# A change to a kernel

A Trainium2 kernel in raw Bass. Each change is traced through the code before it is run; then its result is given, and at the end why.

## The inputs

From the reference program:

~~~python
kernel_name = 'mk_decoder_postln_d4_seqx_r8_01f4f5'
~~~

The reference program's inputs, by name, type and shape:

~~~text
x: float32 [16, 128, 128]
ctx_1024: float32 [16, 128, 128]
mask_BxS2_bk1: bool [16, 128]
mask_BxS2_bk0: bool [16, 128]
L0_attn_Wq: float32 [128, 1024]
L0_attn_bq: float32 [1024]
L0_attn_Wkv: float32 [128, 256]
L0_attn_bkv: float32 [256]
L0_attn_Wo: float32 [1024, 128]
L0_xattn_Wq: float32 [128, 128]
L0_xattn_bq: float32 [128]
L0_xattn_Wk: float32 [128, 128]
L0_xattn_bk: float32 [128]
L0_xattn_Wv: float32 [128, 128]
L0_xattn_bv: float32 [128]
L0_xattn_Wo: float32 [128, 128]
L0_xattn_bo: float32 [128]
L0_ffn_router_w: float32 [8, 128]
L0_ffn_gate_w: float32 [8, 128, 256]
L0_ffn_gate_b: float32 [8, 256]
L0_ffn_up_w: float32 [8, 128, 256]
L0_ffn_up_b: float32 [8, 256]
L0_ffn_down_w: float32 [8, 256, 128]
L0_ffn_down_b: float32 [8, 128]
L1_attn_qkv_w: float32 [128, 384]
L1_attn_qkv_b: float32 [384]
L1_attn_proj_w: float32 [128, 128]
L1_attn_proj_b: float32 [128]
L1_attn_rel_bias: float32 [127, 16]
L1_xattn_Wq: float32 [128, 128]
L1_xattn_bq: float32 [128]
L1_xattn_Wk: float32 [128, 128]
L1_xattn_bk: float32 [128]
L1_xattn_Wv: float32 [128, 128]
L1_xattn_bv: float32 [128]
L1_xattn_Wo: float32 [128, 128]
L1_xattn_bo: float32 [128]
L1_ffn_We: float32 [8, 128, 128]
L1_ffn_be: float32 [8, 128]
L1_ffn_Wg: float32 [128, 8]
L1_ffn_bg: float32 [8]
L2_attn_W_Q: float32 [128, 128]
L2_attn_W_K: float32 [128, 128]
L2_attn_W_V: float32 [128, 128]
L2_attn_W_O: float32 [128, 128]
L2_xattn_Wq: float32 [128, 1024]
L2_xattn_Wkv: float32 [128, 2048]
L2_xattn_Wo: float32 [1024, 128]
L2_xattn_bo: float32 [128]
L2_ffn_w_gate: float32 [384, 128]
L2_ffn_w_up: float32 [384, 128]
L2_ffn_w_down: float32 [128, 384]
L3_attn_Wq: float32 [128, 128]
L3_attn_Wk: float32 [128, 128]
L3_attn_Wv: float32 [128, 128]
L3_attn_Wo: float32 [128, 128]
L3_xattn_g1: float32 [128]
L3_xattn_b1: float32 [128]
L3_xattn_g2: float32 [128]
L3_xattn_b2: float32 [128]
L3_xattn_Wq: float32 [128, 1024]
L3_xattn_Wkv: float32 [128, 2048]
L3_xattn_Wout: float32 [1024, 128]
L3_ffn_ln_gamma: float32 [128]
L3_ffn_ln_beta: float32 [128]
L3_ffn_fc1_q: int32 [128, 512]
L3_ffn_fc1_scales: float32 [1, 512]
L3_ffn_fc1_bias: float32 [512]
L3_ffn_fc2_q: int32 [512, 128]
L3_ffn_fc2_scales: float32 [4, 128]
L3_ffn_fc2_bias: float32 [128]
~~~

## The kernel

This version passes the check below. Parts that the changes do not touch are left out, as marked.

~~~python
from contextlib import ExitStack
import numpy as np
import concourse.bass as bass
from concourse import mybir
F32 = mybir.dt.float32
BF16 = mybir.dt.bfloat16
I32 = mybir.dt.int32
U8 = mybir.dt.uint8
ALU = mybir.AluOpType
ACT = mybir.ActivationFunctionType
AX = mybir.AxisListType
B, S, D = 16, 128, 128
G = 16
# ... lines 14 to 19 left out
PB = 8
PT_RING = 5
WINDOW = 64
# ... lines 23 to 68 left out
REST = {
    "output": {"all": 3, "mqa": 2, "h64c": 1, "down": 5, "lin": 4},
    "stats": {"all": 3, "mqa": 2, "h64c": 1, "lin": 5, "h64m": 4, "down": 5},
    "normalise": {"all": 5, "mqa": 3, "h8": 4, "moe": 7, "h64c": 3, "ffn": 6, "down": 7, "lin": 7},
    "normalise_again": {"all": 6, "mqa": 5, "h8p": 7, "moe": 8, "h64m": 7, "ffn": 4},
    "turn": {"all": 6, "mqa": 5, "h8p": 7, "moe": 10, "h64c": 5, "h64m": 7, "down": 8, "lin": 9},
    "take": {"all": 6, "mqa": 5, "h8p": 7, "moe": 10, "h64c": 5, "h64m": 7, "ffn": 8, "down": 8, "lin": 9},
}
BANKS = {
    "mqa": {"scores": (0, 1, 2), "second": (4,), "values": (5,), "use": (6, 7)},
    "h8": {"scores": (0, 1, 2, 3), "second": (4, 5), "use": (6, 7), "values": (6, 7)},
    "h8p": {"scores": (0, 1, 2, 3), "second": (4, 5), "use": (6, 7), "values": (6, 7)},
    "h8r": {"scores": (0, 1, 2, 3), "second": (4, 5), "use": (6, 7), "values": (6, 7)},
    "moe": {"scores": (0, 1, 2, 3), "second": (4, 5), "use": (6, 7)},
    "lin": {"second": (4, 5), "use": (6, 7)},
    "h64c": {"scores": (0, 1, 2, 3), "second": (4,), "use": (6, 7), "values": (5,)},
    "h64m": {"scores": (0, 1, 2, 3), "second": (4,), "use": (6, 7), "values": (5,)},
    "ffn": {"scores": (0, 1, 2), "second": (3, 4), "use": (5, 6, 7)},
    "down": {"use": (6, 7)},
# ... lines 88 to 93 stand in the diff
    def __init__(self, name, kind, mask=None, ctx=False, bias=False, out_bias=False):
        self.name, self.kind, self.mask, self.ctx, self.bias, self.out_bias = name, kind, mask, ctx, bias, out_bias
LOOP_A = [
    Layer("L0_attn", "mqa", mask="causal"),
    Layer("L0_xattn", "h8", mask="causal", ctx=True, bias=True, out_bias=True),
    Layer("L0_ffn", "moe"),
    Layer("L1_attn", "h8p", mask="relpos", bias=True, out_bias=True),
    Layer("L1_xattn", "h8", ctx=True, bias=True, out_bias=True),
    Layer("L1_ffn", "lin"),
    Layer("L2_attn", "h8r", mask="causal"),
    Layer("L2_xattn", "h64c", ctx=True, out_bias=True),
]
LOOP_C = [
    Layer("L2_ffn", "down"),
    Layer("L3_attn", "h8r", mask="causal"),
    Layer("L3_xattn", "h64m", mask="keys"),
    Layer("L3_ffn", "ffn"),
]
class Plan:
    def __init__(self, layers):
        self.layers = layers
        self.steps = [(L, b) for L in range(len(layers)) for b in range(G)]
        self.before = {s: self.steps.index((L - 1, b)) for s, (L, b) in enumerate(self.steps) if L}
        self.units, self.first, self.last = [], [], []
        for s, (L, b) in enumerate(self.steps):
            self.first.append(len(self.units))
            self.units += [(s, i) for i in range(UNITS[layers[L].kind])]
            self.last.append(len(self.units) - 1)
# ... lines 122 to 126 left out
        self.masks, self.context = {}, {}
        for s, (L, b) in enumerate(self.steps):
            if self.kind(s) == "h64m" or self.kind(s) == "h64c" and b == 0:
                self.masks.setdefault(self.first[s] - 8, []).append(s)
            if self.kind(s) == "h64c":
                self.context.setdefault(self.first[s], []).append(s)
        self.early, self.after = {}, {}
        for s in range(len(self.steps)):
            for name, ahead, eng in EARLY_AHEAD if self.ahead(s) else EARLY[self.kind(s)]:
                made = self.last[self.before[s]] + self.later("take", self.before[s]) if s in self.before else -16
# ... lines 137 to 142 stand in the diff
                if name == "gateT":
                    self.choice.setdefault(at - 2, []).append(s)
            for what in self.rest(s):
                self.after.setdefault(self.last[s] + self.later(what, s), []).append((what, s))
        self.uses, claims = [], []
        for n in self.slots():
            for what, s in self.after.get(n, []):
                if what == "output" and self.kind(s) in PROJECTED or what == "turn":
                    self.uses.append((s, "y", "dve") if what == "output" else (s, "xT", "act"))
                    claims.append(("use", len(self.uses) - 1))
            claims += [("scores", m) for m in self.due["scores"].get(n, [])]
            claims += [("values", m) for m in self.due["values"].get(n, []) if self.closes(m)]
            claims += [("second", m) for m in self.due["second"].get(n, []) if self.kind(self.units[m][0]) != "h64c" or self.closes(m)]
            for s, name, eng in self.early.get(n, []):
                self.uses.append((s, name, eng))
                claims.append(("use", len(self.uses) - 1))
        self.at = {(s, name): u for u, (s, name, _) in enumerate(self.uses)}
        self.bank, self.prior = {}, {}
# ... lines 161 to 176 left out
    def placed(self, stage):
        slots, at, before = {}, -99, -99
        for m, (s, i) in enumerate(self.units):
# ... lines 180 to 182 left out
            now = max(m - LEAD[stage].get(kind, LEAD[stage]["all"]), at, before + 1)
            if stage == "scores" and kind in H8 + ("h64c", "h64m"):
                now = at if i % 2 else max(now, at + 1)
            now = max(now, self.when.get(m, now))
            self.when[m] = now
            slots.setdefault(now, []).append(m)
            at, before = now, at
        return slots
    def closes(self, m):
        s, i = self.units[m]
        return i % 4 == 3 if self.kind(s) in H8 + ("h64m",) else i % 2 == 1 if self.kind(s) == "h64c" else True
    def masked_by_dve(self, s):
# ... lines 195 to 200 stand in the diff
        return sum(self.kind(t) in SOFTMAX for t in range(s)) % n
    def layer(self, s):
        return self.layers[self.steps[s][0]]
    def kind(self, s):
        return self.layer(s).kind
    def next_kind(self, s):
        L = self.steps[s][0] + 1
        return self.layers[L].kind if L < len(self.layers) else None
    def affine_next(self, s):
        return self.next_kind(s) in ("h64m", "ffn")
    def rest(self, s):
        parts = ["output", "stats", "normalise"]
        if self.affine_next(s):
            parts.append("normalise_again")
# ... lines 215 to 234 left out
        return sum(self.kind(s) in STAGES[stage] for s, _ in self.units[:n + 1])
# ... lines 236 to 242 left out
        if self.kind(s) not in TURNED:
# ... lines 244 to 247 left out
def heads_view(ap, n):
    return ap.rearrange("p (n k) -> p n k", n=n)
# ... lines 250 to 257 left out
def quantised_ffn(sb, sem, w, w_in, dram, kept, scope, space, state, ident, neg_half, banks, wide, load_more, cols_of, halves=None):
# ... lines 259 to 265 left out
        return dve.tensor_reduce(to, of, axis=AX.X, op=ALU.max, apply_absolute_value=True)
# ... lines 267 to 308 left out
    CX, KV, stage, kept_halves, stored = halves
# ... lines 310 to 313 left out
    wide_full, wide_taken, fc_ready = sem("wide_full"), sem("wide_taken"), kept["fc_ready"]
# ... lines 315 to 328 left out
    def sync(sp):
        for layer in LOOP_C[1:]:
            sp.dma_start(w[layer.name][:, :], dram[layer.name]).then_inc(w_in[layer.name], 16)
# ... lines 332 to 341 left out
    def vector(dve):
        done = [5]
        def link(op):
            done[0] += 1
            op.then_inc(chain_dve, 1)
            dve.wait_ge(chain_dve, done[0])
        def scale(k):
            if k in BY_ROW:
                dve.wait_ge(top_spread, BY_ROW.index(k) + 1)
                of = top_col
            else:
                dve.wait_ge(max_all, BY_POOL.index(k) + 1)
                of = gmax[:, k:k + 1]
# ... lines 355 to 361 left out
        def row_max(k):
            dve.wait_ge(top_turned, BY_ROW.index(k) + 1)
# ... lines 364 to 451 left out
    def tensor(pe):
# ... lines 453 to 460 left out
        def spread_max(k):
            pe.wait_ge(max_part, k + 1)
            pe.transpose(top_row, pmax[:, k:k + 1], ident).then_inc(top_turned, 1)
            pe.wait_ge(top_ready, BY_ROW.index(k) + 1)
# ... lines 465 to 484 left out
        for u in range(4):
            pe.wait_ge(bank_taken, N_ALL - 6 + u)
            at = cols_of["L3_xattn"][("WqT", "WkT")[u // 2]][0]
# ... lines 488 to 514 left out
    def scalar(act):
        act.activation(warm[:, 0:1], neg_half[:, 0:1], ACT.Sigmoid)
        for u in range(N_W):
            act.wait_ge(bank_full, u + 1)
            act.activation(wt[:, 3 * u:3 * u + 3, :], heads_view(banks[u][:, 0:3 * P], 3), ACT.Copy).then_inc(bank_taken, 1)
        def turned_x(t):
            act.wait_ge(bank_full, x_at[t] + 1)
            act.activation(xqt[:, t * 512:(t + 1) * 512], banks[x_at[t] % 8][:, :], ACT.Copy).then_inc(bank_taken, 1)
        def hidden(k):
            act.wait_ge(bank_full, h_at(k) + 1)
            act.activation(quarter(k), banks[h_at(k) % 8][:, :], ACT.Copy).then_inc(bank_taken, 1)
# ... lines 526 to 550 left out
        for u in range(4):
            act.wait_ge(wide_full, u + 1)
            to = (wide_q, wide_k)[u // 2]
            act.activation(to[:, 4 * (u % 2):4 * (u % 2) + 4, :], heads_view(banks[u][:, :], 4), ACT.Copy, scale=0.125 if u < 2 else 1.0).then_inc(wide_taken, 1)
        act.wait_ge(w_in["L3_xattn"], 16)
        g, e = (w["L3_xattn"][:, c:c + 1] for c in (cols_of["L3_xattn"]["g1"][0], cols_of["L3_xattn"]["b1"][0]))
        for u in range(4, N_WIDE):
            act.wait_ge(wide_full, u + 1)
            act.activation(KV[:, 4 * (u - 4):4 * (u - 4) + 4, 0, :], heads_view(banks[u][:, :], 4), ACT.Identity, scale=g, bias=e).then_inc(wide_taken, 1)
        def halves_taken(low, high):
            for i in range(low, high):
# ... lines 562 to 565 left out
                act.activation(slots[slot_of(m)][:, part_i], half_bank(i)[:, :], ACT.Copy).then_inc(wide_taken, 1)
# ... lines 567 to 585 left out
def decoder_kernel(nc, dram, out, cols):
    ctx = ExitStack()
    with ctx:
# ... lines 589 to 592 left out
        def part(tensor, pack, name):
            a, n = cols[pack][name]
            return tensor[:, a:a + n]
        w_in = {k: sem(f"w_in_{k}") for k in cols}
        body_names = ["x_out",
# ... lines 598 to 601 left out
                      "scores_ready", "negmax_ready", "moved", "exp_done", "rsum_ready", "norm_done",
                      "second_ready", "pt_act", "pt_dve", "values_ready", "out_taken", "sums_taken", "divided",
                      "silu_done", "gate_done", "acc_done", "acc_start", "scaled", "summed",
                      "resid_ready",
                      "logits_ready", "route_exp", "route_ready",
                      "var_ready", "rstd_ready", "x_ready", "stat2_ready", "rstd2_ready", "norm2_ready",
                      "chain_dve", "chain_pool", "keymask_ready",
                      "ctx_stats", "ctx_rstd", "ctx_norm"]
        sems = {n: sem("body_" + n) for n in body_names}
        nums = sorted(x.num for x in sems.values())
        assert nums == list(range(nums[0], nums[-1] + 1))
        body_range = range(nums[0], nums[-1] + 1)
        banks = [ctx.enter_context(nc.psum_tensor(f"bank{i}", [P, 512], F32)) for i in range(8)]
        const = sb("const", [P, sum(n for _, n in cols["const"].values())])
        ident = part(const, "const", "ident")
# ... lines 617 to 621 left out
        neg_half = sb("neg_half", [P, G])
        ones = sb("ones", [P, 32])
        kept = {"wq": sb("wq", [P, 9, D]), "wr": sb("wr", [P, 9, D])}
        for name, n in (("bmax", 36), ("bscale", 36), ("binv", 36), ("xmax", B)):
            kept[name] = sb(name, [P, n])
        for name in ("chain", "wq_ready", "state_max", "fc_ready"):
            kept[name] = sem("b_" + name)
# ... lines 629 to 631 left out
        CX = first_pack[:, 0:G * D].rearrange("p (g d) -> p g d", g=G)
# ... lines 633 to 638 left out
        def load_given(sp, name, to):
            of = dram[name][0:1]
            if name == "mask_bk1":
                sp.dma_start(to[:, :], of.rearrange("a (g k) -> k (a g)", k=S), allow_slow_non_contiguous=True).then_inc(given_in[name], 16)
                return
            of = of.rearrange("a n -> (a n)").partition_broadcast(P) if name[:4] == "mask" else of.rearrange("a p n -> p (a n)")
            sp.dma_start(to[:, :, :].rearrange("p a n -> p (a n)"), of).then_inc(given_in[name], 16)
        near_in = sem("near_in")
        keys_in, values_in = ([sem(f"{n}_in{k}") for k in range(2)] for n in ("keys", "values"))
        qkv_in, bias_in, table_in, tables_ready, ones_ready = (sem(n) for n in ("qkv_in", "bias_in", "table_in", "tables_ready", "ones_ready"))
        def load_first(sp, w, given, near):
            first = LOOP_A[0].name
# ... lines 651 to 655 left out
            sp.dma_start(w[first][:, 0:a + n], dram[first][:, 0:a + n]).then_inc(qkv_in, 16)
            sp.dma_start(w[first][:, o:z + m], dram[first][:, o:z + m]).then_inc(bias_in, 16)
            sp.dma_start(const[:, e:], dram["const"][:, e:]).then_inc(table_in, 16)
            sp.dma_start(const[:, 0:e], dram["const"][:, 0:e]).then_inc(w_in["const"], 16)
            sp.dma_start(w[first][:, a + n:o], dram[first][:, a + n:o]).then_inc(w_in[first], 16)
# ... lines 661 to 664 left out
            for layer in LOOP_A[1:]:
                if layer.kind == "h64c":
                    a, n = cols[layer.name]["Wo"]
                    sp.dma_start(w[layer.name][:, a + n:], dram[layer.name][:, a + n:]).then_inc(w_in[layer.name], 16)
                    sp.dma_start(w[layer.name][:, 0:a], dram[layer.name][:, 0:a]).then_inc(w_in[layer.name], 16)
                    to, of = (x[:, a:a + n].rearrange("p (u c d) -> p u c d", u=2, c=4) for x in (w[layer.name], dram[layer.name]))
                    for j in range(4):
                        for odd in range(2):
                            for t in range(2):
                                sp.dma_start(to[32 * j:32 * j + 32, :, 2 * odd + t, :], of[64 * odd + 32 * t:64 * odd + 32 * t + 32, :, j, :]).then_inc(w_in[layer.name], 16)
                elif layer.kind == "h8p":
                    a, n = cols[layer.name]["relpos"]
                    sp.dma_start(w[layer.name][:, :], dram[layer.name][:, 0:a]).then_inc(w_in[layer.name], 16)
                    of = dram[layer.name][:, a:a + n].rearrange("p (h k) -> p h k", k=S)
                    for half in range(2):
                        rows = slice(WINDOW * half, WINDOW * half + WINDOW)
                        sp.dma_start(near[rows, :, :], of[rows, :, rows]).then_inc(near_in, 16)
                else:
                    sp.dma_start(w[layer.name][:, :], dram[layer.name]).then_inc(w_in[layer.name], 16)
# ... lines 684 to 686 left out
            sp.dma_start(kept["wq"][:, :, :].rearrange("p c d -> p (c d)"), dram["L2_ffn"]).then_inc(w_in["L2_ffn"], 16)
        def make_tables(dve, w, qpe, kpe, pair_pick):
# ... lines 689 to 695 left out
            for half in range(2):
                rows = slice(WINDOW * half, WINDOW * half + WINDOW)
# ... lines 698 to 701 left out
        def run_loop(tag, plan, w, scope, last_loop, given, ffn, down=None, space=None, wide_q=None, wide_k=None, halves=None):
# ... lines 703 to 718 left out
            if last_loop:
                KV, stage, kept_halves, stored = halves
                H = stage[:, 0, :].rearrange("p (a j k) -> p a j k", a=PB, j=2)
                V64 = space[:, 0:4096].rearrange("p (a o d) -> p a o d", a=2, o=2)
# ... lines 723 to 731 left out
            else:
                st6c = sb(tag + "st6c", [P, G, 6], scope=scope)
                mvc = sb(tag + "mvc", [P, G, 2], scope=scope)
                vec = sb(tag + "vec", [P, G], scope=scope)
                rstdc = sb(tag + "rstdc", [P, G], scope=scope)
                qpe = sb("qpe", [P, 8, S], scope=scope)
                kpe = sb("kpe", [P, S], scope=scope)
                Qs = sb(tag + "qs", [P, 2, 8, S], scope=scope)
                inv = sb(tag + "inv", [P, 2, 2, S], scope=scope)
                ends = sb(tag + "ends", [P, 4096], scope=scope)
                K64 = ends[:, 0:2048].rearrange("p (a c k) -> p a c k", a=2, c=8)
                V64 = ends[:, 2048:4096].rearrange("p (a o d) -> p a o d", a=2, o=1)
# ... lines 744 to 747 left out
                near = sb(tag + "near", [P, 16, WINDOW], scope=scope)
# ... lines 749 to 757 left out
                beat = sb(tag + "beat", [P, 2, NE, 2, NE], scope=scope)
                rank = sb(tag + "rank", [P, G, NE], scope=scope)
                pick = sb(tag + "pick", [P, G, NE], scope=scope)
# ... lines 761 to 766 stand in the diff
                gate_wide = sb(tag + "gate_wide", [P, 2, P], scope=scope)
            kinds = [layer.kind for layer in plan.layers]
            pieces = {plan.first[kinds.index("h64c") * G + 4 + 2 * k]: k for k in range(5)} if not last_loop else {}
            names = [plan.layers[L].name for L, _ in plan.steps]
            def used(eng, s, name):
                u = plan.at[s, name]
# ... lines 773 to 794 left out
            def wide(kind):
                return 4 * WINDOW if kind == "h8p" else 512
            def loaded(s):
                return 16 * sum(plan.ahead(t) and plan.ring(t, 2) == plan.ring(s, 2) for t in range(s + 1))
# ... lines 799 to 804 stand in the diff
                wait_once(eng, w_in["const"], 16)
            def weights(eng, s):
                wait_once(eng, w_in[names[s]], 18 * 16 if plan.kind(s) == "h64c" else 16)
            def W(s, name):
                return part(w[names[s]], names[s], name)
            def routed(s):
                return sum(plan.kind(t) in ("moe", "lin") for t in range(s + 1))
            def bank_of(what, k):
                return banks[plan.bank[what, k]]
# ... lines 814 to 841 left out
            def probs_free(eng, n):
                before = [m for m in range(n - PB, -1, -PB) if plan.unit(m)[2] in SOFTMAX][:1]
                for m in before:
                    if plan.unit(m)[2] == "h64c":
                        m += not plan.closes(m)
                        wait_once(eng, sems["values_ready"], plan.count("values", m))
# ... lines 848 to 852 left out
            with nc.Block() as block:
                @block.sync
                def _(sp):
                    if not last_loop:
                        load_first(sp, w, given, near)
                    else:
                        ffn["sync"](sp)
                        for s in range(len(plan.steps)):
                            if plan.ahead(s):
                                m, r = plan.steps[s][1] - (G - AHEAD), plan.ring(s, 2)
                                sp.wait_ge(stored[slot_of(m)], stored_by(m + 1, slot_of(m)))
                                sp.wait_ge(sems["scores_ready"], plan.count("scores", plan.last[s - 2]))
                                sp.dma_start(KX[:, r, 0, :, :].rearrange("p c k -> p (c k)"), kept_halves[m][:, 0:1024]).then_inc(keys_in[r], 16)
                                sp.wait_ge(sems["values_ready"], plan.count("values", plan.last[s - 2]))
                                sp.dma_start(V64[:, r, 0, :], kept_halves[m][:, 1024:2048]).then_inc(values_in[r], 16)
                        for b in range(G):
                            sp.wait_ge(sems["x_ready"], (len(plan.layers) - 1) * G + b + 1)
# ... lines 870 to 872 left out
                def _(pe):
                    def open_use(s, name):
                        bank_free("use", plan.at[s, name])
                        return bank_of("use", plan.at[s, name])
                    def project(s, name):
                        kind, b = plan.kind(s), plan.steps[s][1]
                        bank = open_use(s, name)
                        if kind == "mqa":
# ... lines 881 to 887 stand in the diff
                            kv = CT
                            wait_once(pe, given_in["ctxT"], 16)
                        xt = XT[:, b, :]
# ... lines 891 to 920 left out
                        elif kind == "h64c":
                            half = int(name[1])
# ... lines 923 to 947 left out
                    def scores(n):
# ... lines 949 to 955 left out
                        if kind == "h64m":
# ... lines 957 to 962 left out
                            bank_free("scores", n + 1)
                            for j in range(2):
                                for odd in range(2):
                                    rows = slice(64 * odd, 64 * odd + 64)
                                    mm = pe.matmul(heads_view(bank_of("scores", n + odd)[:, j * 256:(j + 1) * 256], 2), Q64[rows, plan.ring(s, 2), i + j, :],
                                                   KX[rows, plan.ring(s, 2), :, i + j, :], start=True, stop=True)
# ... lines 969 to 971 left out
                        if kind == "h64c":
                            after_reader(pe, s, f"q{i // 2}")
                            after_reader(pe, s, f"k{i // 2}")
                            bank_free("scores", n + 1)
                            for j in range(4):
# ... lines 977 to 983 stand in the diff
                            return
                        if i == 0:
                            if kind in SOFTMAX:
# ... lines 987 to 995 left out
                            if kind == "ffn":
                                if b == 0:
                                    weights(pe, s)
                                    wait_once(pe, kept["fc_ready"], 3)
# ... lines 1000 to 1065 left out
                    def values(n):
                        s, i, kind, b = plan.unit(n)
                        if kind == "h64c":
                            if plan.closes(n):
# ... lines 1070 to 1072 left out
                                for odd in range(2):
                                    for j in range(4):
                                        mm = pe.matmul(bank_of("second", n)[32 * j:32 * j + 32, odd * S:(odd + 1) * S], ones[:, :], Pb[:, (n - 1 + odd) % PB, j * S:(j + 1) * S],
                                                       start=True, stop=True)
                                mm.then_inc(sems["second_ready"], 1)
                                after_reader(pe, s, f"v{i // 2}")
                                bank_free("values", n)
                                for odd in range(2):
                                    for t in range(2):
# ... lines 1082 to 1088 stand in the diff
                        if not plan.closes(n):
                            return
                        stage = plan.copier(n)
                        if kind == "h64m":
# ... lines 1093 to 1122 left out
                        else:
                            for u in range(2):
                                for j in range(2):
                                    for c in range(2):
                                        for odd in range(2):
                                            at = 2 * u + j
# ... lines 1129 to 1178 left out
                def _(act):
                    def take(s, name):
# ... lines 1181 to 1191 left out
                        elif name == "gateT":
                            wait_once(act, ones_ready, 1)
                            op = act.activation(gatewT[0:NE, b % 2, :], bank[0:NE, 0:P], ACT.Copy)
                        elif kind == "h64m" and name[0] == "k":
                            i = int(name[1])
                            if plan.ahead(s):
                                op = act.activation(KX[:, plan.ring(s, 2), 1, 4 * i:4 * i + 4, :], heads_view(bank[:, :], 4), ACT.Copy)
                            else:
                                op = act.activation(KX[:, plan.ring(s, 2), :, 2 * i:2 * i + 2, :].rearrange("p o c k -> p c o k"), bank[:, :].rearrange("p (c o k) -> p c o k", c=2, o=2), ACT.Copy)
                        elif kind == "h64m" and name[0] == "q":
                            i = int(name[1])
                            op = act.activation(Q64[:, plan.ring(s, 2), 4 * i:4 * i + 4, :], heads_view(bank[:, :], 4), ACT.Copy)
                        elif name[0] == "q":
                            half = int(name[1])
# ... lines 1206 to 1212 stand in the diff
                        else:
                            to = plan.next_kind(s)
                            if to == "h64m":
# ... lines 1216 to 1224 left out
                            else:
                                op = act.activation(XT[:, b, :], bank[:, 0:S], ACT.Copy)
                        op.then_inc(sems["proj_by_act"], 1)
                    def front(n):
# ... lines 1229 to 1246 left out
                        elif kind == "moe":
                            if i == 0 and b == 0:
                                weights(act, s)
                            act.wait_ge(sems["scores_ready"], plan.count("scores", n))
# ... lines 1251 to 1256 left out
                        elif kind == "ffn":
                            act.wait_ge(sems["scores_ready"], plan.count("scores", n))
# ... lines 1259 to 1263 left out
                    def turned(n):
# ... lines 1265 to 1273 left out
                        if plan.copier(n) == "pt_act":
                            act.wait_ge(sems["second_ready"], plan.count("second", n))
                            m = plan.count("second", n) - 1
                            act.activation(PT[:, n % PT_RING, 0:wide(kind)], bank_of("second", n)[:, 0:wide(kind)], ACT.Copy).then_inc(sems["pt_act"], 1)
                    def outs(n):
# ... lines 1279 to 1282 left out
                        act.wait_ge(sems["values_ready"], plan.count("values", n))
# ... lines 1284 to 1315 left out
                def _(dve):
                    chain = [0]
                    def link(op):
                        chain[0] += 1
                        op.then_inc(sems["chain_dve"], 1)
                        dve.wait_ge(sems["chain_dve"], chain[0])
                    def take(s, name):
# ... lines 1323 to 1326 left out
                        if kind == "mqa" and name != "kv":
                            half = int(name[1])
# ... lines 1329 to 1399 left out
                    def front(n):
# ... lines 1401 to 1404 left out
                        if kind in STAGES["negmax"]:
                            heads = 2 if kind == "h64m" else 4
                            dve.wait_ge(sems["scores_ready"], plan.count("scores", n))
                            of = heads_view(bank[:, :], heads)
                            if kind in STAGES["moved"]:
                                of = heads_view(Pb[:, n % PB, 0:wide(kind)], heads)
# ... lines 1411 to 1413 left out
                                else:
                                    wait_once(dve, sems["keymask_ready"], attended(s, "h64m") + 1)
                                    add = over(key_mask[:, b % MASK_RING, :, :].rearrange("p a k -> p (a k)"), heads)
                                dve.tensor_tensor(of, heads_view(bank[:, 0:wide(kind)], heads), add, ALU.add).then_inc(sems["moved"], 1)
# ... lines 1418 to 1424 left out
                            dve.tensor_reduce(negmax[:, n % PB, 0:heads], of, axis=AX.X, op=ALU.max, negate=True).then_inc(sems["negmax_ready"], 1)
                        elif kind == "h64c":
                            wait_once(dve, sems["keymask_ready"], 1)
                            dve.wait_ge(sems["scores_ready"], plan.count("scores", n))
# ... lines 1429 to 1436 left out
                    def divide(n):
                        s, i, kind, b = plan.unit(n)
                        if kind == "h64c" and plan.closes(n):
                            k = plan.count("divided", n)
                            dve.wait_ge(sems["second_ready"], plan.count("second", n))
                            dve.reciprocal(inv[:, k % 2, :, :], heads_view(bank_of("second", n)[:, 0:2 * S], 2)).then_inc(sems["sums_taken"], 1)
                            dve.wait_ge(sems["sums_taken"], k)
                            dve.wait_ge(sems["values_ready"], plan.count("values", n))
# ... lines 1445 to 1453 left out
                    def back(n):
                        s, i, kind, b = plan.unit(n)
                        if plan.copier(n) == "pt_dve":
                            m = plan.count("second", n) - 1
                            dve.wait_ge(sems["second_ready"], m + 1)
                            dve.tensor_copy(PT[:, n % PT_RING, 0:wide(kind)], bank_of("second", n)[:, 0:wide(kind)]).then_inc(sems["pt_dve"], 1)
# ... lines 1460 to 1483 left out
                    def add_and_stats(s):
                        b, kind = plan.steps[s][1], plan.kind(s)
                        if kind in PROJECTED:
                            u = plan.at[s, "y"]
                            if plan.layer(s).out_bias:
                                dve.wait_ge(sems["resid_ready"], 1 + sum(plan.layer(t).out_bias for t in range(s)))
# ... lines 1490 to 1492 left out
                            dve.tensor_tensor(R[:, b % R_RING, :], bank_of("use", u)[:, 0:D], R[:, b % R_RING, :] if plan.layer(s).out_bias else X[:, b, :], ALU.add).then_inc(sems["proj_by_dve"], 1)
# ... lines 1494 to 1502 left out
                    def normalise(s):
                        b = plan.steps[s][1]
                        dve.wait_ge(sems["rstd_ready"], s + 1)
                        dve.tensor_scalar(X[:, b, :], R[:, b % R_RING, :], mv[:, b, 0:1], rstd[:, b:b + 1], ALU.subtract, ALU.mult).then_inc(sems["x_ready"], 1)
                        if plan.affine_next(s):
                            dve.wait_ge(sems["x_ready"], s + 1)
                            link(dve.bn_stats(st6b[:, b, :], X[:, b, :]))
                            link(dve.bn_aggr(mv2[:, b, :], st6b[:, b, :]))
                            dve.tensor_scalar(ve2[:, b:b + 1], mv2[:, b, 1:2], EPS, None, ALU.add).then_inc(sems["stat2_ready"], 1)
                    def normalise_again(s):
                        b = plan.steps[s][1]
                        dve.wait_ge(sems["rstd2_ready"], 1 + sum(plan.affine_next(t) for t in range(s)))
                        dve.tensor_scalar(LH[:, b % R_RING, :], X[:, b, :], mv2[:, b, 0:1], rstd2[:, b:b + 1], ALU.subtract, ALU.mult).then_inc(sems["norm2_ready"], 1)
                    def context_stats(s):
                        b = plan.steps[s][1]
                        wait_once(dve, given_in["ctx"], 16)
                        link(dve.bn_stats(st6c[:, b, :], CX[:, b, :]))
                        link(dve.bn_aggr(mvc[:, b, :], st6c[:, b, :]))
                        dve.tensor_scalar(vec[:, b:b + 1], mvc[:, b, 1:2], EPS, None, ALU.add).then_inc(sems["ctx_stats"], 1)
                    def normalise_context(s):
                        b = plan.steps[s][1]
                        dve.wait_ge(sems["ctx_rstd"], b + 1)
                        dve.tensor_scalar(CX[:, b, :], CX[:, b, :], mvc[:, b, 0:1], rstdc[:, b:b + 1], ALU.subtract, ALU.mult).then_inc(sems["ctx_norm"], 1)
                    if last_loop:
                        ffn["vector"](dve)
                    else:
                        make_tables(dve, w, qpe, kpe, pair_pick)
                    for n in plan.slots():
                        if n in pieces:
                            ffn["weights"](dve, pieces[n])
                        for s in plan.context.get(n - 1, []):
                            normalise_context(s)
                        for s in plan.context.get(n, []):
                            context_stats(s)
                        for s in plan.choice.get(n - 1, []):
                            choose(s)
                        for what, s in plan.after.get(n, []):
                            if what == "stats":
                                add_and_stats(s)
                            if what == "normalise":
                                normalise(s)
                                if not last_loop and plan.next_kind(s) is None:
                                    ffn["state_max"](dve, plan.steps[s][1], sems["x_ready"], s + 1)
# ... lines 1546 to 1561 left out
                def _(pool):
                    chain = [0]
                    def link(op):
                        chain[0] += 1
                        op.then_inc(sems["chain_pool"], 1)
                        pool.wait_ge(sems["chain_pool"], chain[0])
# ... lines 1568 to 1580 left out
                    def start_sum(s):
# ... lines 1582 to 1584 left out
                        wait_once(pool, kept["fc_ready"], 3)
                        link(pool.tensor_tensor(R[:, b % R_RING, :], X[:, b, :], half_b2[:, :], ALU.add))
                        pool.tensor_tensor(R[:, b % R_RING, :], R[:, b % R_RING, :], X[:, b, :], ALU.add).then_inc(sems["acc_start"], 1)
                    def probabilities(n):
                        s, i, kind, b = plan.unit(n)
                        if kind in SOFTMAX:
                            heads = 2 if kind == "h64m" else 4
                            pool.wait_ge(sems["rsum_ready"], plan.count("norm", n))
                            p = heads_view(Pb[:, n % PB, 0:wide(kind)], heads)
                            pool.tensor_tensor(p, p, along(rinv[:, n % PB, 0:heads], wide(kind) // heads), ALU.mult).then_inc(sems["norm_done"], 1)
                    def expert_sum(m):
# ... lines 1596 to 1598 left out
                        link(pool.tensor_tensor(t[:, 0:2, :], t[:, 0:2, :], t[:, 2:4, :], ALU.add))
                        link(pool.tensor_tensor(t[:, 0, :], t[:, 0, :], t[:, 1, :], ALU.add))
                        after_reader(pool, s, "biases")
                        pool.tensor_tensor(R[:, b % R_RING, :], R[:, b % R_RING, :], t[:, 0, :], ALU.add).then_inc(sems["summed"], 1)
                    def context_rstd(s):
                        b = plan.steps[s][1]
                        pool.wait_ge(sems["ctx_stats"], b + 1)
                        pool.tensor_tensor(rstdc[:, b:b + 1], vec[:, b:b + 1], neg_half[:, 0:1], ALU.pow).then_inc(sems["ctx_rstd"], 1)
                    def mask(s):
                        b = plan.steps[s][1]
                        if plan.kind(s) == "h64m":
                            if b >= MASK_RING:
                                wait_once(pool, sems["moved"], plan.count("moved", plan.last[s - MASK_RING]))
                            pool.wait_ge(given_in["mask_bk0"], 16)
                            op = pool.tensor_scalar(key_mask[:, b % MASK_RING, 0, :], mask_u8[:, b, :], -NEG, NEG, ALU.mult, ALU.add)
# ... lines 1614 to 1617 left out
                    if not last_loop:
                        pool.memset(neg_half[:, :], -0.5)
# ... lines 1620 to 1627 left out
                    for n in plan.slots():
                        for s in plan.context.get(n, []):
                            context_rstd(s)
                        for what, s in plan.after.get(n, []):
                            b = plan.steps[s][1]
                            if what == "stats":
                                pool.wait_ge(sems["var_ready"], s + 1)
                                pool.tensor_tensor(rstd[:, b:b + 1], ve[:, b:b + 1], neg_half[:, 0:1], ALU.pow).then_inc(sems["rstd_ready"], 1)
                            if what == "normalise" and plan.affine_next(s):
                                pool.wait_ge(sems["stat2_ready"], 1 + sum(plan.affine_next(t) for t in range(s)))
                                pool.tensor_tensor(rstd2[:, b:b + 1], ve2[:, b:b + 1], neg_half[:, 0:1], ALU.pow).then_inc(sems["rstd2_ready"], 1)
# ... lines 1639 to 1654 left out
        with ExitStack() as scope:
# ... lines 1656 to 1660 left out
            ffn = quantised_ffn(sb, sem, w, w_in, dram, kept, scope, None, X, ident, neg_half, banks, None, None, cols)
            run_loop("a_", Plan(LOOP_A), w, scope, False, given, ffn)
        with ExitStack() as scope:
# ... lines 1664 to 1679 left out
            KV = sb("kv", [P, G, 2, S], scope=scope)
            kept_halves = nc.dram_tensor("kept_halves", (AHEAD, P, 2048), F32)
            stored = [sem(f"stored{k}") for k in range(4)]
            with ExitStack() as own:
                ffn = quantised_ffn(sb, sem, w, w_in, dram, kept, own, space, X, ident, neg_half, banks,
                                    (wide_q, wide_k, fc1, fc2, fc1_q, fc2_q, half_b2, q_in), load_context, cols, (CX, KV, stage, kept_halves, stored))
            run_loop("c_", Plan(LOOP_C), w, scope, True, given, ffn, ffn["down"], space, wide_q, wide_k, (KV, stage, kept_halves, stored))
def rope_tables():
# ... lines 1688 to 1695 left out
    rows = lambda a: np.tile(a.astype(f), (16, 1))
# ... lines 1697 to 1753 left out
def kernel(**inputs):
# ... lines 1755 to 1758 left out
    arrays, cols = {}, {}
    for name, parts in packs.items():
        cols[name], at = {}, 0
# ... lines 1762 to 1777 left out
    for name, a in arrays.items():
        dram[name] = nc.dram_tensor("in_" + name, a.shape, mybir.dt.from_np(a.dtype), kind="ExternalInput").ap()
# ... lines 1780 to 1784 left out
~~~

## The check

Each version is built for the chip and then run in the instruction-level simulator with its race detector on. The run must end, and the outputs must be finite and agree with the reference within bounds. A version can fail by a data race, a semaphore race, a deadlock, NaN or inf, wrong values, a read of memory that it has not written, or a refusal by the build. The simulator fills memory that was never written with NaN and refuses most reads of bytes that still belong to an earlier tile.

## Change 1, to the kernel above

~~~diff
--- before.py
+++ after.py
@@ -88,6 +88,11 @@
 }
 AHEAD = 10
 EARLY_AHEAD = [("q0", 11, "act"), ("k0", 9, "dve"), ("q1", 7, "dve"), ("k1", 5, "act"), ("v2", 3, "dve"), ("v3", 1, "act")]
+KEPT = 4
+KEPT_FROM = 0
+KEPT_VALUES = 6
+KEPT_SLOT = 1
+KEPT_JOBS = ("k0", "k1", "v0", "v1")
 MASKED_BY_DVE = ("L0_attn",)
 PT_ACT = {"h8": (3,), "h8p": (3,), "h8r": (1, 2, 3)}
 class Layer:
@@ -137,6 +142,8 @@
                 if name in ("gateT", "biases"):
                     made += 2 + (name == "biases")
                 at = max(self.first[s] - ahead, made)
+                if self.made_before(s, name):
+                    at = self.made_at(s, name)
                 self.early.setdefault(at, []).append((s, name, eng))
                 if name == "qk":
                     self.spread.setdefault(at, []).append(s)
@@ -195,6 +202,17 @@
         return self.layer(s).mask == "causal" and self.layer(s).name in MASKED_BY_DVE
     def ahead(self, s):
         return self.kind(s) == "h64m" and self.steps[s][1] >= G - AHEAD
+    def kept(self, s):
+        return self.kind(s) == "h64c" and self.steps[s][1] < KEPT
+    def made_before(self, s, name):
+        b = self.steps[s][1]
+        return self.kind(s) == "h64c" and (name in KEPT_JOBS and b < KEPT or name[0] == "v" and b < KEPT_VALUES)
+    def made_at(self, s, name):
+        b = self.steps[s][1]
+        L = [layer.kind for layer in self.layers].index("lin")
+        if b >= KEPT:
+            return self.first[self.steps.index((L - 1, 3 + 6 * (b - KEPT) + 3 * int(name[1])))] + KEPT_SLOT
+        return self.first[self.steps.index((L, KEPT_FROM + 4 * b + KEPT_JOBS.index(name)))] + 0
     def later(self, what, s):
         return REST[what].get(self.kind(s), REST[what]["all"]) + (self.affine_next(s) and what in ("turn", "take"))
     def ring(self, s, n):
@@ -761,6 +779,12 @@
                 scaled_ring = ends[:, 0:1024].rearrange("p (a j d) -> p a j d", a=2, j=4)
                 pair_ring = ends[:, 1024:2048].rearrange("p (a j d) -> p a j d", a=2, j=4)
                 wsum = sb(tag + "wsum", [P, G], scope=scope)
+                a = cols["L0_ffn"]["gate_w"][0]
+                kept_context = []
+                for k in range(3):
+                    of = w["L0_ffn"][:, a + 2048 * k:a + 2048 * k + 2048]
+                    kept_context.append((of[:, 0:1024].rearrange("p (c k) -> p c k", c=8), of[:, 1024:2048]))
+                kept_context.append((qpe[:, :, :], near[:, :, :].rearrange("p a k -> p (a k)")))
                 winv = sb(tag + "winv", [P, G], scope=scope)
                 gatew = sb(tag + "gatew", [P, G, NE], scope=scope)
                 gatewT = sb(tag + "gatew_t", [P, 2, S], scope=scope)
@@ -799,6 +823,12 @@
             def stage_free(eng):
                 for k in range(2, 4):
                     wait_once(eng, stored[k], stored_by(AHEAD, k))
+            def context_keys(s):
+                if plan.kept(s):
+                    return kept_context[plan.steps[s][1]][0]
+                return K64[:, plan.ring(s, 2), :, :]
+            def context_values(s):
+                return kept_context[plan.steps[s][1]][1] if plan.kept(s) else V64[:, plan.ring(s, 2), 0, :]
             def attended(s, kind):
                 return sum(plan.kind(t) == kind for t in range(s))
             def constants_in(eng):
@@ -881,7 +911,7 @@
                             wait_once(pe, qkv_in, 16)
                         elif b == 0:
                             weights(pe, s)
-                        if name not in ("gateT", "biases") and kind != "h64m":
+                        if name not in ("gateT", "biases") and kind != "h64m" and not plan.made_before(s, name):
                             state_t_ready(pe, s)
                         kv = XT
                         if plan.layer(s).ctx and name != "q0" and name != "q1":
@@ -977,7 +1007,7 @@
                                 c = 2 * i + j
                                 for odd in range(2):
                                     rows = slice(64 * odd, 64 * odd + 64)
-                                    mm = pe.matmul(bank_of("scores", n + odd)[:, j * S:(j + 1) * S], K64[rows, plan.ring(s, 2), c, :], Qs[rows, plan.ring(s, 2), c, :],
+                                    mm = pe.matmul(bank_of("scores", n + odd)[:, j * S:(j + 1) * S], context_keys(s)[rows, c, :], Qs[rows, plan.ring(s, 2), c, :],
                                                    start=True, stop=True)
                                     if j == 3:
                                         mm.then_inc(sems["scores_ready"], 1)
@@ -1082,7 +1112,7 @@
                                         for j in range(4):
                                             d = 64 * (4 * (i - 1) + 2 * j + odd) + 32 * t
                                             c = 2 * odd + t
-                                            mm = pe.matmul(bank_of("values", n)[32 * j:32 * j + 32, c * S:(c + 1) * S], V64[:, plan.ring(s, 2), 0, d:d + 32],
+                                            mm = pe.matmul(bank_of("values", n)[32 * j:32 * j + 32, c * S:(c + 1) * S], context_values(s)[:, d:d + 32],
                                                            Pb[:, (n - 1 + odd) % PB, j * S:(j + 1) * S], start=True, stop=True)
                                 mm.then_inc(sems["values_ready"], 1)
                             return
@@ -1206,7 +1236,10 @@
                             op = act.activation(Qs[:, plan.ring(s, 2), 4 * half:4 * half + 4, :], heads_view(bank[:, :], 4), ACT.Copy, scale=0.125)
                         elif kind == "h64c" and name[0] == "k":
                             half = int(name[1])
-                            op = act.activation(K64[:, plan.ring(s, 2), 4 * half:4 * half + 4, :], heads_view(bank[:, :], 4), ACT.Copy)
+                            op = act.activation(context_keys(s)[:, 4 * half:4 * half + 4, :], heads_view(bank[:, :], 4), ACT.Copy)
+                        elif kind == "h64c" and name[0] == "v":
+                            half = int(name[1])
+                            op = act.activation(context_values(s)[:, half * 512:(half + 1) * 512], bank[:, :], ACT.Copy)
                         elif name[0] == "v":
                             i = int(name[1])
                             op = act.activation(V64[:, plan.ring(s, 2), i // 2, (i % 2) * 512:(i % 2 + 1) * 512], bank[:, :], ACT.Copy)
~~~

### Trace

1. Diff hunks in order.
 - Constants: `KEPT=4`, `KEPT_FROM=0`, `KEPT_VALUES=6`, `KEPT_SLOT=1` and `KEPT_JOBS`.
 - `Plan.__init__`: the slot `at` of some h64c projections is replaced by `made_at`. This alters the order of `self.uses` and the claims on banks 6 and 7.
 - New methods `kept`, `made_before` and `made_at`.
 - `kept_context`: three windows of 2048 columns in `w["L0_ffn"]` from `gate_w`, and a fourth pair made of `qpe` and `near`.
 - New helpers `context_keys` and `context_values`.
 - PE `project`: `state_t_ready` is skipped for the jobs made early.
 - PE scores and values: operands come from the helpers instead of `K64` and `V64`.
 - ACT `take`: the k destination is altered, and an h64c v branch is added.

2. Placement. The kinds of `LOOP_A` are mqa, h8, moe, h8p, h8, lin, h8r, h64c, so `index("lin")` is 5 and h64c is layer 7.
 - b=0: k0, k1, v0, v1 go to the first units of (5,0), (5,1), (5,2), (5,3).
 - b=1: (5,4) to (5,7).
 - b=3: (5,12) to (5,15), the last index being 0+12+3 = 15, within G=16.
 - b=4: `made_before` is true only for v. v0 gives 3+0+0 = 3, so `first[(4,3)] + 1`; v1 gives (4,6)+1.
 - b=5: v0 gives (4,9)+1 and v1 gives (4,12)+1.
 Indices are in range. The values of steps b=4 and b=5 are therefore made in layer 4, before any job of b=0, which starts in layer 5.

3. Destination shapes. `of` is 2048 wide: keys take 0:1024 as `[P,8,128]` and values take 1024:2048. ACT writes `[:, 4*half:4*half+4, :]` from a 512-column bank, which is 4×128. The v write is `half*512:(half+1)*512`, again 512. For b=3, `qpe` is `[P,8,S]`, and `near` is `[P,16,64]`, flattened to 1024. The shapes match. All are F32-sized uses in SBUF, which ScalarE may write and TensorE may read. The columns of `gate_w` are built in omitted lines, so whether 6144 fit inside it is not printed.

4. Does a kept key or value overwrite something still in use? `L0_ffn` belongs to moe, layer 2. The overwrites begin in layer 5, and ACT waits for moe's `scores_ready` in `front`, which follows PE's reads of its gating weights. `near` is the relative-position block of h8p, layer 3. ACT writes it in layer 5 only after the projection that PE issues late in its queue. The guards between PE and DVE are partly omitted, but the layers separate them by a chain of x, turn and projection. No fault is visible here.

5. The V64 ring for b=4 and b=5. Since b=0..3 read `kept_context`, they leave `V64` alone. `ring(s,2)` alternates over consecutive softmax steps, so b=4 and b=5 take both slots. Their first readers are their own values units in layer 7. `scaled_ring` and `pair_ring` occupy `ends` columns 0:2048, while `V64` occupies 2048:4096, so the lin layer in between does not touch them through those names. K64 for b=4 keeps its old slot in time, and only v is moved early. That overlap closes.

6. Is skipping `state_t_ready` sound? The early names are k0, k1, v0 and v1. Project takes `kv = CT` when `ctx` is set and the name is neither q0 nor q1, and waits `given_in["ctxT"]` at 16. None of these jobs needs the turned state as its context operand. q0 and q1 are not in `made_before`, because `"q0"[0]` is not "v" and it is absent from `KEPT_JOBS`, so they still wait.

7. The other operand of those matmuls is the weight block of `L2_xattn`. Who waits for its load? In `project`:
`if kind == "mqa": ... wait_once(pe, qkv_in, 16)` and `elif b == 0: weights(pe, s)`.
`weights` is `wait_once(eng, w_in[names[s]], 18 * 16 ...)`, so the wait for 288 on `w_in["L2_xattn"]` is issued by PE only when b is 0. Before the change, every h64c job of b=0 preceded those of b=4, so this single wait covered the layer.

8. PE order after the change. Early jobs are issued by slot:
 - (4,3)+1: project(s of b=4, "v0"). kind is h64c and b=4, so no `weights` call. `plan.made_before` is true, so no `state_t_ready` either. Only the bank and `ctxT` waits remain.
 - (4,6)+1: b=4 v1, the same.
 - (4,9)+1 and (4,12)+1: b=5, the same.
 - (5,0): b=0 k0 is the first job to call `weights`.
 So four projections read Wv of `w["L2_xattn"]` before the first wait on its load.

9. Could another wait order it? The pack arrives by 18 DMAs on SP: the part after Wo, the part before Wo, and 16 for Wo. PE has by then waited for `w_in` of earlier layers, up to `L1_xattn`. `load_first` issues L1_ffn, L2_attn and L2_xattn after that one, so those earlier semaphores do not cover it. The Trainium skill's DMA page also says that completion is not FIFO per issuing engine and only the full increment shows that data landed. `bank_free` relates only to a PSUM bank's previous reader. `ctxT` is a different load, into another tensor. An engine's later wait for 288 in (5,0) does not order its earlier reads. The h64c arm of `project` is partly omitted (in lines 923 to 947), but the printed weight wait is the `b == 0` one.

10. Would the data have landed anyway? Layer 4 runs long after the start, so the bytes are probably there and the values finite and right. The conflict is still a DMA write and a PE read of the same SBUF bytes that no semaphore orders, which the race detector judges by order rather than by luck.

11. Remaining places. Readers use `after_reader(pe, s, ...)` for k and v, which follows `plan.at`, so the moved jobs are still counted by their new use number. Claims and issue both follow `slots()`, so the order on banks 6 and 7 stays consistent and no cycle appears.

12. Weighing. The unwaited weight read in step 8 occurs on every schedule, and at an earlier slot than anything else suspected. The space in `gate_w` and hidden aliases of `ends` rest on lines left out. The forecast is a data race between the load of `L2_xattn` and PE's v0 projection for b=4.

Verdict before the run: it fails with a data race (chance of passing: 20 in 100).

### Result

The version failed with a data race.

~~~text
RaceCondition: Single-core race (core 0)
READ(w_L2_xattn) without proper synchronization with prior op WRITE(w_L2_xattn) that updates w_in_L2_xattn to 32, but this READ only waited on w_in_L2_xattn >= 0. The prior op is SDMA packets on HWDGE queue of SP (qSPDynamicHW) engines 0,1,2,3,4,5,6,7,8,9,10,11,12,13,14,15 (#19 on engine 0).
Prior Instruction I-71 :  SP DMACopy out=[dt.float32@w_L2_xattn_set:[[4224, 128], [1, 3072]]] in=[dt.float32@in_L2_xattn_set:[[4224, 128], [1, 3072]]] queue=qSPDynamicHW mode=Copy oob_is_err=True cce_op=AluOpType.bypass single_packet=False ant_dge_precooked=True  update:S[w_in_L2_xattn]+=16
Current Instruction I-4410 :  PE Matmult wait:S[body_proj_by_act]>=120 out=[dt.float32@bank6_set:[[512, 128], [1, 512]]] in=[dt.float32@w_L2_xattn_set+2048:[[4224, 128], [1, 512]], dt.float32@ctx_t_set+512:[[2048, 128], [1, 128]]] start_tensor_calc=True stop_tensor_calc=True tile_size=(128, 128) tile_position=(0, 0)  update:S[body_proj_ready]++1
~~~

## Trying a fix

Steps 7 and 8 found it: I-4410 reads `w_L2_xattn` at +2048 with `ctx_t` at +512, b=4's context, while `w_in_L2_xattn` was waited only to 0 and I-71 raises it to 32. Early jobs need the full 288 before their own first read.

~~~diff
--- before.py
+++ after.py
@@ -910,5 +910,5 @@
                         if kind == "mqa":
                             wait_once(pe, qkv_in, 16)
-                        elif b == 0:
+                        elif b == 0 or plan.made_before(s, name):
                             weights(pe, s)
                         if name not in ("gateT", "biases") and kind != "h64m" and not plan.made_before(s, name):
~~~

PE now waits for 288 before b=4's v0, whatever job comes first. All 18 loads are issued by SP in `load_first`, and nothing printed makes them depend on layer 4, so no deadlock is expected. Later calls likely cost no second wait. The remaining risk is a fault that the race hid: the reuse of `gate_w`, `qpe`, `near` or `ends`, whose other accesses stand partly in left-out lines. That leaves a pass likely, not certain. Chance of passing: 82 in 100.

The patched version passed the check.

The run confirms that the added wait closes the race and that no second fault hid behind it for the check; the patched version was not run on a chip. It is a cure: each early job reaches `weights` before its first read of the pack. All moved jobs keep their slots, so no part of the change is given up. That later calls cost no second wait rests on the left-out body of `wait_once`, as "likely" says. No other printed place needs mending.

## Why change 1 failed

The deciding rule comes from the message and from the Trainium skill's DMA page: a read must be ordered after the load, here by a wait for the load's full count, because only the full count, not a partial one, shows that the data has landed. That wait may stand earlier in the reading engine's own queue, or on another engine whose later signal the reading engine waits for. Before the change the queue order protected these lines: the job that waits came ahead of all the others of its layer.

On a chip the read is unordered too. The load was issued long before and has probably finished (not run), but nothing guarantees it.

The trace in hindsight. The forecast before the run was right. Step 7 found the `b == 0` condition, and step 8 decided the case by setting slots (4,3), (4,6), (4,9) and (4,12) against (5,0); both hold. The result settles step 9's doubt about the `project` lines left out: no hidden wait covered this read. Steps 3, 4 and 5 rested partly on lines left out (the width of `gate_w`, the guards on `near`, other users of `ends`). The patched version keeps `kept_context`, the moved jobs of b=0 to 3 and the early V64 writes of b=4 and b=5, and it passed. That supports all three steps, under the simulator only.

To carry over. When jobs are moved earlier and a load wait is issued only by the job with b=0, list the jobs in the new queue order and check that the waiting job still precedes every other reader of that load on its engine, or that a reader ahead of it is ordered after the load by another wait.
